# A change to a kernel

A Trainium2 kernel in raw Bass. Each change is traced through the code before it is run; then its result is given, and at the end why.

## The inputs

From the reference program:

~~~python
kernel_name = 'mk_adj_preln_d1_adj_512_03c6d8'
_drawn_inputs = setup_inputs
def setup_inputs(seed: int = 0):
    np.random.seed(seed)
    _w = jnp.asarray
    def _rec_inputs():
        import jax
        import jax.numpy as jnp
        _gk = jax.random.key(seed)
        x = 7.34e-05 + 1 * jax.random.normal(jax.random.fold_in(_gk, 1), (16, 1024, 512), jnp.float32)
        _w = (1.0 + jnp.arange(1024, dtype=jnp.float32)) ** -0.5
        _w = _w / _w.mean()
        _pij = jnp.clip(0.015625 * _w[:, None] * _w[None, :], 0.0, 1.0)
        _a = jax.random.uniform(jax.random.fold_in(_gk, 2), (1024, 1024)) < _pij
        _a = jnp.logical_or(_a, jnp.swapaxes(_a, -1, -2))
        _a = jnp.logical_or(_a, jnp.eye(1024, dtype=bool))
        _af = _a.astype(jnp.float32)
        adj = _af
        return x, adj
    x, adj = _rec_inputs()
    def _L0_gnn_setup():
        import jax, jax.numpy as jnp
        import numpy as np
        B, N, D, H = (16, 1025, 512, 8)
        LN_EPS = 1e-05
        def _make_mask(key, n):
            n_proto = n - 1
            adj = jax.random.bernoulli(key, 0.03, (n_proto, n_proto)).astype(jnp.float32)
            adj = jnp.clip(adj + adj.T + jnp.eye(n_proto, dtype=jnp.float32), 0.0, 1.0)
            mask = jnp.zeros((n, n), dtype=jnp.float32)
            mask = mask.at[0, :].set(1.0).at[:, 0].set(1.0)
            mask = mask.at[1:, 1:].set(adj)
            return mask
        key = jax.random.key(seed)
        ks = jax.random.split(key, 7)
        s = 1.0 / np.sqrt(D)
        return {'x': jax.random.normal(ks[0], (B, N, D), dtype=jnp.float32), 'w_qkv': jax.random.uniform(ks[1], (D, 3 * D), dtype=jnp.float32, minval=-s, maxval=s), 'w_proj': jax.random.uniform(ks[2], (D, D), dtype=jnp.float32, minval=-s, maxval=s), 'b_proj': jnp.zeros((D,), dtype=jnp.float32), 'ln_gamma': jnp.ones((D,), dtype=jnp.float32), 'ln_beta': jnp.zeros((D,), dtype=jnp.float32), 'attn_mask': _make_mask(ks[3], N)}
    _L0_gnn_all = _L0_gnn_setup()
    _L0_gnn_in = {k: v for k, v in _L0_gnn_all.items() if k in ('w_qkv', 'w_proj', 'b_proj', 'ln_gamma', 'ln_beta', )}
    del _L0_gnn_all
    return {
        "x": x,
        "adj": adj,
        "L0_gnn_w_qkv": _L0_gnn_in["w_qkv"],
        "L0_gnn_w_proj": _L0_gnn_in["w_proj"],
        "L0_gnn_b_proj": _L0_gnn_in["b_proj"],
        "L0_gnn_ln_gamma": _L0_gnn_in["ln_gamma"],
        "L0_gnn_ln_beta": _L0_gnn_in["ln_beta"],
    }
def setup_inputs(seed=0):
    import zlib
    import numpy as np
    out = dict(_drawn_inputs(seed))
    spreads = {'L0_gnn_b_proj': (0.0, 0.1), 'L0_gnn_ln_gamma': (1.0, 0.2), 'L0_gnn_ln_beta': (0.0, 0.1)}
    factors = {}
    for name, (base, spread) in spreads.items():
        noise = np.random.default_rng([zlib.crc32(name.encode()), seed]).standard_normal(out[name].shape)
        drawn = base * np.exp(spread * noise) if base else spread * noise
        out[name] = jnp.asarray(drawn.astype(out[name].dtype))
    for name, factor in factors.items():
        out[name] = (out[name] * factor).astype(out[name].dtype)
    return out
~~~

## The kernel

This version passes the check below.

~~~python
from contextlib import ExitStack
import numpy as np
import concourse.bass as bass
from concourse import mybir
P = 128
B, N, D = 16, 1024, 512
HEADS = 8
HD = D // HEADS
TILES = N // P
KT = D // P
PAIRS = HEADS // 2
STEPS = 2 * TILES
CHUNKS = TILES // 2
SLOTS = PAIRS * STEPS
HALF = N // 2
XRING = 4
F32 = mybir.dt.float32
F32R = mybir.dt.float32r
F16 = mybir.dt.float16
BF16 = mybir.dt.bfloat16
I32 = mybir.dt.int32
ALU = mybir.AluOpType
ACT = mybir.ActivationFunctionType
AX_X = mybir.AxisListType.X
RMAX = bass.bass_isa.ReduceOp.max
EPS = 1e-5
ATT_SCALE = float(HD) ** -0.5
MASKED = -1e30
HUGE = 3e38
H_SCALE_LOG2 = 8
W_TOP_LOG2 = 13
MANT = 23
def fill_slots():
    fill = {}
    for t in range(TILES):
        fill[2 * t + 1] = ("proj", t)
    for i, s in enumerate((2, 4, 8, 12)):
        fill[s] = ("qk", 1, i)
    for i, s in enumerate((2, 4, 8, 12)):
        fill[STEPS + s] = ("qk", 2, i)
    for i, s in enumerate((1, 5, 9, 13)):
        fill[STEPS + s] = ("v", 1, i)
    for i, s in enumerate((2, 6, 10, 14)):
        fill[2 * STEPS + s] = ("qk", 3, i)
    for t in range(TILES):
        fill[3 * STEPS + t] = ("ht", t)
    for i in range(4):
        fill[3 * STEPS + TILES + 2 * i] = ("qk", 0, i)
        fill[3 * STEPS + TILES + 2 * i + 1] = ("v", 0, i)
    return fill
FILL = fill_slots()
LN_AT = 3 * STEPS
PREPARE = [FILL[s] for s in range(LN_AT, SLOTS)]
def build(nc, x, adj, w_qkv, w_proj, b_proj, gamma, beta, out):
    x_tiles = x.rearrange("b (t p) d -> (b t) p d", p=P)
    out_tiles = out.rearrange("b (t p) d -> (b t) p d", p=P)
    with ExitStack() as ctx:
        def sb(name, shape, dt):
            return ctx.enter_context(nc.sbuf_tensor(name, shape, dt))
        def psum(name, shape, dt):
            return ctx.enter_context(nc.psum_tensor(name, shape, dt))
        def sem(name):
            return ctx.enter_context(nc.semaphore(name))
        mask = sb("mask", [P, TILES, N], BF16)
        w_hi = sb("w_hi", [P, KT, 3 * D], F16)
        w_lo = sb("w_lo", [P, KT, 3 * D], F16)
        w_out = sb("w_out", [P, KT, D], F32)
        bias_b = sb("bias_b", [P, D], F32)
        gamma_b = sb("gamma_b", [P, D], F32)
        beta_b = sb("beta_b", [P, D], F32)
        ident = sb("ident", [P, P], F32)
        ht_hi = sb("ht_hi", [P, KT, N], F16)
        ht_lo = sb("ht_lo", [P, KT, N], F16)
        q_st = sb("q_st", [P, 2, 2, N], F32R)
        k_st = sb("k_st", [P, 2, 2, N], F32R)
        k_sw = sb("k_sw", [P, 2, 2, N], F32R)
        v = sb("v", [P, 2, TILES, 2 * P], F32)
        probs = sb("probs", [P, 2, N], F32)
        pt = sb("pt", [P, 2, 2, TILES, 2 * P], F32)
        ot = sb("ot", [P, PAIRS, N], F32)
        xt = sb("xt", [P, XRING, D], F32)
        o_t = sb("o_t", [P, 2, D], F32)
        norm_t = sb("norm_t", [P, D], F32)
        neg_max = sb("neg_max", [P, 2], F32)
        row_sum = sb("row_sum", [P, 2], F32)
        inv_sum = sb("inv_sum", [P, 2], F32)
        x_st = sb("x_st", [P, 2, 6], F32)
        x_mv = sb("x_mv", [P, 2, 2], F32)
        x_aff = sb("x_aff", [P, 2, 4], F32)
        o_st = sb("o_st", [P, 2, 6], F32)
        o_mv = sb("o_mv", [P, 2, 2], F32)
        o_aff = sb("o_aff", [P, 2, 2], F32)
        minus_half = sb("minus_half", [P, 1], F32)
        minus_one = sb("minus_one", [P, 1], F32)
        eps = sb("eps", [P, 1], F32)
        w_amax = sb("w_amax", [P, 8], F32)
        w_exp = sb("w_exp", [P, 4], I32)
        w_stage = pt[:].rearrange("p a h t n -> p (a h t n)")[:, 0:KT * 3 * D].rearrange(
            "p (k n) -> p k n", k=KT)
        adj_stage = pt[:].rearrange("p a h t n -> p (a h t n)").rearrange("p (t n) -> p t n", t=TILES)
        w_abs = v[:].rearrange("p a t n -> p (a t n)")[:, 0:3 * D].bitcast(I32)
        ps_s = psum("ps_s", [P, 2, N], F32)
        ps_t = psum("ps_t", [P, 2, 4, P], F32)
        ps_o = psum("ps_o", [P, 2, 2 * P], F32)
        ps_f = psum("ps_f", [P, HALF], F32)
        x_loaded = [sem(f"x_loaded{r}") for r in range(XRING)]
        out_stored = [sem(f"out_stored{r}") for r in range(XRING)]
        k_swapped = [sem(f"k_swapped{i}") for i in range(4)]
        w_loaded = sem("w_loaded")
        adj_loaded = sem("adj_loaded")
        w_out_loaded = sem("w_out_loaded")
        bias_loaded = sem("bias_loaded")
        gamma_loaded = sem("gamma_loaded")
        beta_loaded = sem("beta_loaded")
        zeroed = sem("zeroed")
        ident_ready = sem("ident_ready")
        consts_ready = sem("consts_ready")
        w_prep = sem("w_prep")
        w_max_ready = sem("w_max_ready")
        w_ready = sem("w_ready")
        mask_ready = sem("mask_ready")
        scores_ready = sem("scores_ready")
        masked = sem("masked")
        exp_ready = sem("exp_ready")
        inverted = sem("inverted")
        probs_ready = sem("probs_ready")
        transposed = sem("transposed")
        pt_ready = sem("pt_ready")
        heads_ready = sem("heads_ready")
        ot_ready = sem("ot_ready")
        done = {k: sem(f"{k}_done") for k in ("ht", "qk", "v", "proj")}
        high = {k: sem(f"{k}_high") for k in ("ht", "qk")}
        read = {k: sem(f"{k}_read") for k in ("ht", "qk", "v", "proj")}
        x_stats = sem("x_stats")
        x_moments = sem("x_moments")
        x_var = sem("x_var")
        x_neg = sem("x_neg")
        x_dev = sem("x_dev")
        x_affine = sem("x_affine")
        h_ready = sem("h_ready")
        o_stats = sem("o_stats")
        o_moments = sem("o_moments")
        o_var = sem("o_var")
        o_dev = sem("o_dev")
        o_normed = sem("o_normed")
        x_plus_beta = sem("x_plus_beta")
        x_plus_o = sem("x_plus_o")
        o_gamma = sem("o_gamma")
        out_ready = sem("out_ready")
        carried = sem("carried")
        block = ctx.enter_context(nc.Block())
        def count(unit, b):
            if unit[0] == "proj":
                return (b - 1) * TILES + unit[1] + 1
            if unit[0] == "ht":
                return (b + 1) * TILES + unit[1] + 1
            ahead = 1 if unit[1] == 0 else 0
            if unit[0] == "qk":
                return ((b + ahead) * PAIRS + unit[1]) * 4 + unit[2] + 1
            return ((b + ahead) * 2 + unit[1]) * 4 + unit[2] + 1
        def units_of(b, first, last):
            return {s: u for s, u in FILL.items()
                    if not (first and u[0] == "proj") and not (last and s >= LN_AT)}
        def since(eng, signal, n):
            if isinstance(n, int) and n <= 0:
                return
            eng.wait_ge(signal, n)
        def carry_wait():
            nc.vector.sem_inc(carried, 1)
        def ln_load(b, t):
            if isinstance(b, int) and b == 0:
                return t // XRING + 1
            return 4 * b - 2 + t // XRING + 1
        def res_load(b, t):
            if isinstance(b, int) and b == B - 1:
                return 4 * b + 2 + t // XRING + 1
            return 4 * b + 4 + t // XRING + 1
        def stores(b, t):
            return 2 * b + t // XRING + 1
        def run(engine_loop, batch):
            batch(0, True, False)
            with engine_loop(1, B - 1) as b:
                batch(b, False, False)
            batch(B - 1, False, True)
        @block.sync
        def _(sp):
            def load_ln(b, t):
                r = t % XRING
                if t >= XRING:
                    sp.wait_ge(done["ht"], count(("ht", t - XRING), b - 1))
                elif not (isinstance(b, int) and b <= 1):
                    sp.wait_ge(out_stored[r], 16 * stores(b - 2, t + XRING))
                elif b == 1:
                    sp.wait_ge(done["ht"], count(("ht", t + XRING), -1))
                sp.dma_start(xt[:, r, :], x_tiles[b * TILES + t]).then_inc(x_loaded[r], 16)
            def load_res(b, t):
                r = t % XRING
                if t >= XRING or (isinstance(b, int) and b == B - 1):
                    before = stores(b, t - XRING) if t >= XRING else stores(b - 1, t + XRING)
                    sp.wait_ge(out_stored[r], 16 * before)
                else:
                    sp.wait_ge(done["ht"], count(("ht", t + XRING), b))
                sp.dma_start(xt[:, r, :], x_tiles[b * TILES + t]).then_inc(x_loaded[r], 16)
            def store(b, t):
                r = t % XRING
                sp.wait_ge(out_ready, b * TILES + t + 1)
                sp.dma_start(out_tiles[b * TILES + t], xt[:, r, :]).then_inc(out_stored[r], 16)
            def swap(unit, b):
                _, pair, i = unit
                a = pair % 2
                sp.wait_ge(read["qk"], count(unit, b))
                for side in range(2):
                    to = slice(side * HD, side * HD + HD)
                    fro = slice((1 - side) * HD, (1 - side) * HD + HD)
                    keys = slice(i * HALF, (i + 1) * HALF)
                    sp.dma_start(k_sw[to, a, :, keys].bitcast(F32),
                                 k_st[fro, a, :, keys].bitcast(F32)).then_inc(k_swapped[2 * i + side], 16)
            def batch(b, first, last):
                units = units_of(b, first, last)
                for s in range(SLOTS):
                    unit = units.get(s - 1)
                    if unit and unit[0] == "qk" and unit[2] < 2:
                        swap(unit, b)
                    if not first:
                        if s % 2 and 5 <= s < 5 + 2 * TILES:
                            store(b - 1, (s - 5) // 2)
                        for t in range(TILES):
                            if s == max(0, 2 * t - 3):
                                load_res(b - 1, t)
                    if not last and 0 <= s - (LN_AT - 3) < TILES:
                        load_ln(b + 1, s - (LN_AT - 3))
            for t in range(XRING):
                sp.dma_start(xt[:, t, :], x_tiles[t]).then_inc(x_loaded[t], 16)
            for row, tile, signal in ((b_proj, bias_b, bias_loaded), (gamma, gamma_b, gamma_loaded),
                                      (beta, beta_b, beta_loaded)):
                sp.dma_start(tile[:], row.rearrange("(a n) -> a n", a=1).broadcast_to([P, D])).then_inc(signal, 16)
            sp.dma_start(w_stage, w_qkv.rearrange("(k p) n -> p k n", p=P)).then_inc(w_loaded, 16)
            sp.wait_ge(w_ready, 2)
            sp.dma_start(adj_stage, adj.rearrange("(t p) n -> p t n", p=P)).then_inc(adj_loaded, 16)
            for t in range(XRING, TILES):
                load_ln(0, t)
            sp.dma_start(w_out[:], w_proj.rearrange("(k p) n -> p k n", p=P)).then_inc(w_out_loaded, 16)
            for unit in PREPARE:
                if unit[0] == "qk" and unit[2] < 2:
                    swap(unit, -1)
            run(sp.Fori, batch)
            for t in range(TILES):
                load_res(B - 1, t)
                if t >= 1:
                    store(B - 1, t - 1)
            store(B - 1, TILES - 1)
            for r in range(XRING):
                sp.wait_ge(out_stored[r], 16 * stores(B - 1, XRING + r))
        @block.tensor
        def _(pe):
            def scores(b, w, s):
                g = b * SLOTS + w * STEPS + s
                a, h, j = w % 2, s % 2, 2 * (s // 4) + s % 4 // 2
                if s == 0:
                    pe.wait_ge(read["qk"], (b * PAIRS + w) * 4 + 3)
                    for i in range(4):
                        pe.wait_ge(k_swapped[i], 16 * (b * PAIRS + w + 1))
                if s == STEPS // 2:
                    pe.wait_ge(read["qk"], (b * PAIRS + w) * 4 + 4)
                since(pe, exp_ready, g - 1)
                for n in range(2):
                    keys = slice(n * HALF, (n + 1) * HALF)
                    q = q_st[:, a, h, j * P:(j + 1) * P]
                    nc.tensor.matmul(ps_s[:, s % 2, keys], q, k_sw[:, a, h, keys], start=True, stop=False)
                    last = nc.tensor.matmul(ps_s[:, s % 2, keys], q, k_st[:, a, h, keys], start=False, stop=True)
                last.then_inc(scores_ready, 1)
            def transposes(g, parity):
                pe.wait_ge(probs_ready, g + 1)
                for half in range(2):
                    since(pe, pt_ready, 2 * g - 1 + half)
                    for i in range(4):
                        t = half * 4 + i
                        last = nc.tensor.transpose(ps_t[:, half, i, :], probs[:, parity, t * P:(t + 1) * P], ident[:])
                    last.then_inc(transposed, 1)
            def values(b, w, c):
                n = (b * PAIRS + w) * CHUNKS + c
                pe.wait_ge(pt_ready, 8 * (n + 1))
                since(pe, ot_ready, n - 1)
                if c == 0 and w % 2 == 0:
                    pe.wait_ge(read["v"], (b * 2 + w // 2 + 1) * 4)
                for t in range(TILES):
                    for h in range(2):
                        col = (w % 2) * P + h * HD
                        last = nc.tensor.matmul(ps_o[h * HD:(h + 1) * HD, c % 2, :], v[:, w // 2, t, col:col + HD],
                                                pt[:, c % 2, h, t, :], start=(t == 0), stop=(t == TILES - 1))
                last.then_inc(heads_ready, 1)
            def split_matmuls(dst, stationary, moving):
                n = 0
                for k in range(KT):
                    for sa, mo in ((0, 1), (1, 0), (0, 0)):
                        last = nc.tensor.matmul(dst, stationary(k, sa), moving(k, mo),
                                                start=(n == 0), stop=(n == 3 * KT - 1))
                        n += 1
                return last
            def do(unit, b, before):
                if before:
                    pe.wait_ge(read[before[0][0]], count(*before))
                kind = unit[0]
                w_, h_ = (w_hi, w_lo), (ht_hi, ht_lo)
                if kind == "proj":
                    t = unit[1]
                    pe.wait_ge(ot_ready, ((b - 1) * PAIRS + PAIRS - 1) * CHUNKS + t // 2 + 1)
                    for k in range(KT):
                        last = nc.tensor.matmul(ps_f[:], ot[:, k, t * P:(t + 1) * P], w_out[:, k, :],
                                                start=(k == 0), stop=(k == KT - 1))
                elif kind == "ht":
                    t = unit[1]
                    pe.wait_ge(h_ready, count(unit, b))
                    for k in range(KT):
                        last = nc.tensor.transpose(ps_f[:, k * P:(k + 1) * P],
                                                   xt[:, t % XRING, k * P:(k + 1) * P], ident[:])
                elif kind == "qk":
                    _, pair, i = unit
                    col = (D if i < 2 else 0) + pair * P
                    rows = slice(i % 2 * HALF, (i % 2 + 1) * HALF)
                    last = split_matmuls(ps_f[:], lambda k, part: w_[part][:, k, col:col + P],
                                         lambda k, part: h_[part][:, k, rows])
                else:
                    _, half, i = unit
                    col = 2 * D + half * 2 * P
                    for e in range(2):
                        rows = slice((2 * i + e) * P, (2 * i + e + 1) * P)
                        last = split_matmuls(ps_f[:, e * 2 * P:(e + 1) * 2 * P],
                                             lambda k, part: h_[part][:, k, rows],
                                             lambda k, part: w_[part][:, k, col:col + 2 * P])
                last.then_inc(done[kind], 1)
            def batch(b, first, last):
                units = units_of(b, first, last)
                before = (PREPARE[-1], b - 1)
                for s in range(SLOTS):
                    g = b * SLOTS + s
                    scores(b, s // STEPS, s % STEPS)
                    if s >= 2 or not first:
                        transposes(g - 2, s % 2)
                    if s % 4 == 2 and (s > 2 or not first):
                        c = s // 4 - 1
                        if c >= 0:
                            values(b, c // CHUNKS, c % CHUNKS)
                        else:
                            values(b - 1, PAIRS - 1, CHUNKS - 1)
                    if s in units:
                        do(units[s], b, before)
                        before = (units[s], b)
            pe.wait_ge(ident_ready, 1)
            before = None
            for unit in PREPARE:
                if unit == ("qk", 0, 0):
                    pe.wait_ge(w_ready, 2)
                do(unit, -1, before)
                before = (unit, -1)
            pe.wait_ge(w_out_loaded, 16)
            run(pe.Fori, batch)
            for g in range(B * SLOTS - 2, B * SLOTS):
                transposes(g, g % 2)
            values(B - 1, PAIRS - 1, CHUNKS - 1)
            before = (("qk", PAIRS - 1, 3), B - 1)
            for t in range(TILES):
                do(("proj", t), B, before)
                before = (("proj", t), B)
        @block.vector
        def _(dve):
            def normalise(g, parity):
                dve.wait_ge(exp_ready, g + 1)
                nc.vector.reciprocal(inv_sum[:, parity:parity + 1], row_sum[:, parity:parity + 1]).then_inc(inverted, 1)
                dve.wait_ge(inverted, g + 1)
                nc.vector.tensor_scalar(probs[:, parity, :], probs[:, parity, :], inv_sum[:, parity:parity + 1],
                                        None, ALU.mult).then_inc(probs_ready, 1)
            def mask_and_max(g, s):
                dve.wait_ge(scores_ready, g + 1)
                carry_wait()
                j = 2 * (s // 4) + s % 4 // 2
                nc.vector.tensor_tensor_reduce(ps_s[:, s % 2, :], ps_s[:, s % 2, :], mask[:, j, :], -ATT_SCALE,
                                               HUGE, ALU.add, ALU.min, neg_max[:, s % 2:s % 2 + 1]).then_inc(masked, 1)
            def take(unit, b):
                kind, n = unit[0], count(unit, b)
                dve.wait_ge(done[kind], n)
                if kind == "proj":
                    t = unit[1]
                    dve.wait_ge(x_plus_o, n)
                    nc.vector.tensor_tensor(o_t[:, t % 2, :], ps_f[:], bias_b[:], ALU.add).then_inc(read[kind], 1)
                    dve.wait_ge(read[kind], n)
                    nc.vector.bn_stats(o_st[:, t % 2, :], o_t[:, t % 2, :]).then_inc(o_stats, 1)
                    dve.wait_ge(o_stats, n)
                    carry_wait()
                    nc.vector.bn_aggr(o_mv[:, t % 2, :], o_st[:, t % 2, :]).then_inc(o_moments, 1)
                elif kind == "ht":
                    rows = slice(unit[1] * P, (unit[1] + 1) * P)
                    dve.wait_ge(high[kind], n)
                    nc.vector.scalar_tensor_tensor(
                        out=ht_lo[:, :, rows], in0=ps_f[:].rearrange("p (k n) -> p k n", k=KT),
                        scalar=2.0 ** H_SCALE_LOG2, in1=ht_hi[:, :, rows], op0=ALU.mult,
                        op1=ALU.subtract).then_inc(read[kind], 1)
                elif kind == "qk":
                    _, pair, i = unit
                    dst = k_st if i < 2 else q_st
                    rows = slice(i % 2 * HALF, (i % 2 + 1) * HALF)
                    dve.wait_ge(high[kind], n)
                    for h in range(2):
                        here = slice(h * HD, (h + 1) * HD)
                        there = slice((1 - h) * HD, (1 - h) * HD + HD)
                        last = nc.vector.scalar_tensor_tensor(
                            out=dst[there, pair % 2, h, rows], in0=ps_f[here, :], scalar=w_exp[here, 2:3].bitcast(F32),
                            in1=dst[here, pair % 2, h, rows].bitcast(F32), op0=ALU.mult, op1=ALU.subtract)
                    last.then_inc(read[kind], 1)
                else:
                    _, half, i = unit
                    nc.vector.tensor_scalar(v[:, half, 2 * i:2 * i + 2, :], ps_f[:].rearrange("p (e n) -> p e n", e=2),
                                            w_exp[:, 2:3].bitcast(F32), None, ALU.mult).then_inc(read[kind], 1)
            def standardise(b, t):
                n = b * TILES + t + 1
                dve.wait_ge(o_dev, n)
                since(dve, out_ready, n - 1)
                nc.vector.tensor_scalar(norm_t[:], o_t[:, t % 2, :], o_mv[:, t % 2, 0:1], o_aff[:, t % 2, 1:2],
                                        ALU.subtract, ALU.mult).then_inc(o_normed, 1)
            def x_statistics(b, t):
                n = b * TILES + t + 1
                dve.wait_ge(x_loaded[t % XRING], 16 * ln_load(b, t))
                since(dve, x_affine, n - 2)
                nc.vector.bn_stats(x_st[:, t % 2, :], xt[:, t % XRING, :]).then_inc(x_stats, 1)
                dve.wait_ge(x_stats, n)
                carry_wait()
                nc.vector.bn_aggr(x_mv[:, t % 2, :], x_st[:, t % 2, :]).then_inc(x_moments, 1)
            def batch(b, first, last):
                units = units_of(b, first, last)
                for s in range(SLOTS):
                    g = b * SLOTS + s
                    if s >= 1 or not first:
                        normalise(g - 1, (s - 1) % 2)
                    if s == 0:
                        take(PREPARE[-1], b - 1)
                    elif s - 1 in units:
                        take(units[s - 1], b)
                    mask_and_max(g, s % STEPS)
                    if not first and s % 2 and 3 <= s < 3 + 2 * TILES:
                        standardise(b - 1, (s - 3) // 2)
                    if not last and 0 <= s - (LN_AT - 2) < TILES:
                        x_statistics(b + 1, s - (LN_AT - 2))
            def power_of_two(step):
                nc.vector.tensor_scalar(w_exp[:, 0:1], w_amax[:, 5:6].bitcast(I32), 0x7F800000, None,
                                        ALU.bitwise_and).then_inc(w_prep, 1)
                dve.wait_ge(w_prep, step + 1)
                nc.vector.tensor_scalar(w_exp[:, 3:4], w_exp[:, 0:1], float(40 << MANT), None,
                                        ALU.max).then_inc(w_prep, 1)
                dve.wait_ge(w_prep, step + 2)
                nc.vector.tensor_scalar(w_exp[:, 1:2], w_exp[:, 3:4], -1.0, float((254 + W_TOP_LOG2) << MANT),
                                        ALU.mult, ALU.add).then_inc(w_prep, 1)
                nc.vector.tensor_scalar(w_exp[:, 2:3], w_exp[:, 3:4], float(-((W_TOP_LOG2 + H_SCALE_LOG2) << MANT)),
                                        None, ALU.add).then_inc(w_prep, 1)
                dve.wait_ge(w_prep, step + 4)
            for t in range(2):
                x_statistics(0, t)
            dve.wait_ge(w_loaded, 16)
            for k in range(KT):
                if k:
                    dve.wait_ge(w_prep, 2 * k)
                nc.vector.tensor_scalar(w_abs, w_stage[:, k, :].bitcast(I32), 0x7FFFFFFF, None,
                                        ALU.bitwise_and).then_inc(w_prep, 1)
                dve.wait_ge(w_prep, 2 * k + 1)
                nc.vector.tensor_reduce(w_amax[:, k:k + 1], w_abs.bitcast(F32), AX_X, ALU.max).then_inc(w_prep, 1)
            dve.wait_ge(w_prep, 2 * KT)
            nc.vector.tensor_reduce(w_amax[:, 4:5], w_amax[:, 0:KT], AX_X, ALU.max).then_inc(w_prep, 1)
            dve.wait_ge(w_max_ready, 1)
            power_of_two(2 * KT + 1)
            nc.vector.tensor_scalar(w_hi[:], w_stage, w_exp[:, 1:2].bitcast(F32), None, ALU.mult).then_inc(w_ready, 1)
            dve.wait_ge(w_ready, 1)
            nc.vector.scalar_tensor_tensor(
                out=w_lo[:].rearrange("p k n -> p (k n)"), in0=w_stage.rearrange("p k n -> p (k n)"),
                scalar=w_exp[:, 1:2].bitcast(F32), in1=w_hi[:].rearrange("p k n -> p (k n)"),
                op0=ALU.mult, op1=ALU.subtract).then_inc(w_ready, 1)
            for t in range(2, TILES):
                x_statistics(0, t)
                take(("ht", t - 2), -1)
            take(("ht", TILES - 2), -1)
            take(("ht", TILES - 1), -1)
            dve.wait_ge(adj_loaded, 16)
            nc.vector.tensor_scalar(mask[:], adj_stage, 0.0, MASKED, ALU.is_equal, ALU.mult).then_inc(mask_ready, 1)
            for unit in PREPARE[TILES:-1]:
                take(unit, -1)
            dve.wait_ge(mask_ready, 1)
            dve.wait_ge(bias_loaded, 16)
            run(dve.Fori, batch)
            normalise(B * SLOTS - 1, 1)
            for t in range(TILES + 1):
                if t < TILES:
                    if t >= 2:
                        dve.wait_ge(o_normed, (B - 1) * TILES + t - 1)
                    take(("proj", t), B)
                if t:
                    standardise(B - 1, t - 1)
        @block.scalar
        def _(act):
            def high_part(unit, b):
                kind, n = unit[0], count(unit, b)
                act.wait_ge(done[kind], n)
                if kind == "ht":
                    rows = slice(unit[1] * P, (unit[1] + 1) * P)
                    nc.scalar.activation(ht_hi[:, :, rows], ps_f[:].rearrange("p (k n) -> p k n", k=KT),
                                         ACT.Copy, scale=2.0 ** H_SCALE_LOG2).then_inc(high[kind], 1)
                else:
                    _, pair, i = unit
                    dst = k_st if i < 2 else q_st
                    rows = slice(i % 2 * HALF, (i % 2 + 1) * HALF)
                    for h in range(2):
                        here = slice(h * HD, (h + 1) * HD)
                        last = nc.scalar.activation(dst[here, pair % 2, h, rows], ps_f[here, :], ACT.Copy,
                                                    scale=w_exp[here, 2:3].bitcast(F32))
                    last.then_inc(high[kind], 1)
            def copy_transposed(g, s, n):
                if s % 4 == 0:
                    since(act, heads_ready, n - 1)
                h, c, col = s % 2, s // 4 % 2, s % 4 // 2 * P
                for half in range(2):
                    act.wait_ge(transposed, 2 * g + half + 1)
                    nc.scalar.activation(pt[:, c, h, half * 4:half * 4 + 4, col:col + P], ps_t[:, half, :, :],
                                         ACT.Copy).then_inc(pt_ready, 1)
            def copy_heads(b, w, c):
                act.wait_ge(heads_ready, (b * PAIRS + w) * CHUNKS + c + 1)
                nc.scalar.activation(ot[:, w, c * 2 * P:(c + 1) * 2 * P], ps_o[:, c % 2, :],
                                     ACT.Copy).then_inc(ot_ready, 1)
            def exponential(g, parity):
                act.wait_ge(masked, g + 1)
                since(act, transposed, 2 * (g - 1))
                nc.scalar.activation(probs[:, parity, :], ps_s[:, parity, :], ACT.Exp,
                                     bias=neg_max[:, parity:parity + 1], scale=-1.0,
                                     accum_out=row_sum[:, parity:parity + 1]).then_inc(exp_ready, 1)
            def relu_norm(b, t):
                act.wait_ge(x_affine, b * TILES + t + 1)
                nc.scalar.activation(xt[:, t % XRING, :], xt[:, t % XRING, :], ACT.Relu,
                                     bias=x_aff[:, t % 2, 3:4], scale=x_aff[:, t % 2, 1:2]).then_inc(h_ready, 1)
            def batch(b, first, last):
                units = units_of(b, first, last)
                for s in range(SLOTS):
                    g = b * SLOTS + s
                    if s - 1 in units and units[s - 1][0] in ("ht", "qk"):
                        high_part(units[s - 1], b)
                    if s % 4 == 3 and (s > 3 or not first):
                        c = s // 4 - 1
                        if c >= 0:
                            copy_heads(b, c // CHUNKS, c % CHUNKS)
                        else:
                            copy_heads(b - 1, PAIRS - 1, CHUNKS - 1)
                    if s >= 2 or not first:
                        copy_transposed(g - 2, (s - 2) % STEPS, b * (SLOTS // 4) + (s - 2) // 4)
                    exponential(g, s % 2)
                    if not last and 0 <= s - (LN_AT - 1) < TILES:
                        relu_norm(b + 1, s - (LN_AT - 1))
            for t in range(TILES):
                relu_norm(0, t)
                high_part(("ht", t), -1)
            for unit in PREPARE:
                if unit[0] == "qk":
                    high_part(unit, -1)
            run(act.Fori, batch)
            for g in range(B * SLOTS - 2, B * SLOTS):
                copy_transposed(g, g % STEPS, g // 4)
            copy_heads(B - 1, PAIRS - 1, CHUNKS - 1)
        @block.gpsimd
        def _(pool):
            def x_scale_and_shift(b, t):
                n, a = b * TILES + t + 1, t % 2
                pool.wait_ge(x_moments, n)
                since(pool, h_ready, n - 2)
                nc.gpsimd.tensor_tensor(x_aff[:, a, 0:1], x_mv[:, a, 1:2], eps[:], ALU.add).then_inc(x_var, 1)
                nc.gpsimd.tensor_tensor(x_aff[:, a, 2:3], x_mv[:, a, 0:1], minus_one[:], ALU.mult).then_inc(x_neg, 1)
                pool.wait_ge(x_var, n)
                nc.gpsimd.tensor_tensor(x_aff[:, a, 1:2], x_aff[:, a, 0:1], minus_half[:], ALU.pow).then_inc(x_dev, 1)
                pool.wait_ge(x_neg, n)
                pool.wait_ge(x_dev, n)
                nc.gpsimd.tensor_tensor(x_aff[:, a, 3:4], x_aff[:, a, 2:3], x_aff[:, a, 1:2],
                                        ALU.mult).then_inc(x_affine, 1)
            def add_beta(b, t):
                n, r = b * TILES + t + 1, t % XRING
                pool.wait_ge(x_loaded[r], 16 * res_load(b, t))
                nc.gpsimd.tensor_tensor(xt[:, r, :], xt[:, r, :], beta_b[:], ALU.add).then_inc(x_plus_beta, 1)
            def finish(b, t):
                n, r, a = b * TILES + t + 1, t % XRING, t % 2
                pool.wait_ge(o_moments, n)
                nc.gpsimd.tensor_tensor(o_aff[:, a, 0:1], o_mv[:, a, 1:2], eps[:], ALU.add).then_inc(o_var, 1)
                pool.wait_ge(o_var, n)
                nc.gpsimd.tensor_tensor(o_aff[:, a, 1:2], o_aff[:, a, 0:1], minus_half[:], ALU.pow).then_inc(o_dev, 1)
                pool.wait_ge(x_plus_beta, n)
                nc.gpsimd.tensor_tensor(xt[:, r, :], xt[:, r, :], o_t[:, a, :], ALU.add).then_inc(x_plus_o, 1)
                pool.wait_ge(o_normed, n)
                nc.gpsimd.tensor_tensor(norm_t[:], norm_t[:], gamma_b[:], ALU.mult).then_inc(o_gamma, 1)
                pool.wait_ge(o_gamma, n)
                pool.wait_ge(x_plus_o, n + 2)
                nc.gpsimd.tensor_tensor(xt[:, r, :], xt[:, r, :], norm_t[:], ALU.add).then_inc(out_ready, 1)
            def batch(b, first, last):
                if not first:
                    add_beta(b - 1, 0)
                    for t in range(TILES):
                        if t + 1 < TILES:
                            add_beta(b - 1, t + 1)
                        finish(b - 1, t)
                if not last:
                    for t in range(TILES):
                        x_scale_and_shift(b + 1, t)
            nc.gpsimd.memset(ident[:], 0.0).then_inc(zeroed, 1)
            for tile, value in ((minus_half, -0.5), (minus_one, -1.0), (eps, EPS)):
                nc.gpsimd.memset(tile[:], value).then_inc(consts_ready, 1)
            for a in range(2):
                nc.gpsimd.memset(o_t[:, a, :], 0.0).then_inc(x_plus_o, 1)
            pool.wait_ge(zeroed, 1)
            nc.gpsimd.affine_select(out=ident[:], in_=ident[:], compare_op=ALU.not_equal, fill=1.0, base=0,
                                    pattern=[[-1, P]], channel_multiplier=1).then_inc(ident_ready, 1)
            pool.wait_ge(consts_ready, 3)
            x_scale_and_shift(0, 0)
            x_scale_and_shift(0, 1)
            pool.wait_ge(w_prep, 2 * KT + 1)
            nc.gpsimd.partition_all_reduce(w_amax[:, 5:6], w_amax[:, 4:5], P, RMAX).then_inc(w_max_ready, 1)
            for t in range(2, TILES):
                x_scale_and_shift(0, t)
            pool.wait_ge(beta_loaded, 16)
            pool.wait_ge(gamma_loaded, 16)
            run(pool.Fori, batch)
            add_beta(B - 1, 0)
            for t in range(TILES):
                if t + 1 < TILES:
                    add_beta(B - 1, t + 1)
                finish(B - 1, t)
INPUTS = ("x", "adj", "L0_gnn_w_qkv", "L0_gnn_w_proj", "L0_gnn_b_proj", "L0_gnn_ln_gamma", "L0_gnn_ln_beta")
def kernel(**inputs):
    import concourse.bacc as bacc
    from concourse.bass_utils import run_bass_kernel_spmd
    nc = bacc.Bacc("TRN2", target_bir_lowering=False, num_devices=1)
    arrays, args = {}, []
    for name in INPUTS:
        a = np.ascontiguousarray(inputs[name])
        arrays[f"in_{name}"] = a
        args.append(nc.dram_tensor(f"in_{name}", a.shape, mybir.dt.from_np(a.dtype), kind="ExternalInput").ap())
    args.append(nc.dram_tensor("out", (B, N, D), F32, kind="ExternalOutput").ap())
    build(nc, *args)
    r = run_bass_kernel_spmd(nc, [arrays], core_ids=[0])
    return r.results[0]["out"]
~~~

## The check

Each version is built for the chip and then run in the instruction-level simulator with its race detector on. The run must end, and the outputs must be finite and agree with the reference within bounds. A version can fail by a data race, a semaphore race, a deadlock, NaN or inf, wrong values, a read of memory that it has not written, or a refusal by the build. The simulator fills memory that was never written with NaN and refuses most reads of bytes that still belong to an earlier tile.

## Change 1, to the kernel above

~~~diff
--- before.py
+++ after.py
@@ -30,27 +30,24 @@
 H_SCALE_LOG2 = 8
 W_TOP_LOG2 = 13
 MANT = 23
-def fill_slots():
-    fill = {}
-    for t in range(TILES):
-        fill[2 * t + 1] = ("proj", t)
-    for i, s in enumerate((2, 4, 8, 12)):
-        fill[s] = ("qk", 1, i)
-    for i, s in enumerate((2, 4, 8, 12)):
-        fill[STEPS + s] = ("qk", 2, i)
-    for i, s in enumerate((1, 5, 9, 13)):
-        fill[STEPS + s] = ("v", 1, i)
-    for i, s in enumerate((2, 6, 10, 14)):
-        fill[2 * STEPS + s] = ("qk", 3, i)
-    for t in range(TILES):
-        fill[3 * STEPS + t] = ("ht", t)
-    for i in range(4):
-        fill[3 * STEPS + TILES + 2 * i] = ("qk", 0, i)
-        fill[3 * STEPS + TILES + 2 * i + 1] = ("v", 0, i)
-    return fill
-FILL = fill_slots()
-LN_AT = 3 * STEPS
-PREPARE = [FILL[s] for s in range(LN_AT, SLOTS)]
+PROJ_AT = (1, 3, 6, 9, 11, 14, 17, 19)
+HT_AT = (43, 44, 45, 46, 48, 49, 51, 52)
+QK_AT = ((53, 55, 59, 62), (4, 8, 12, 21), (23, 25, 27, 33), (37, 39, 41, 42))
+V_AT = ((47, 50, 57, 61), (29, 31, 35, 36))
+FILL = {}
+for t in range(TILES):
+    FILL[PROJ_AT[t]] = ("proj", t)
+    FILL[HT_AT[t]] = ("ht", t)
+for n, slots in enumerate(QK_AT):
+    for i, s in enumerate(slots):
+        FILL[s] = ("qk", n, i)
+for n, slots in enumerate(V_AT):
+    for i, s in enumerate(slots):
+        FILL[s] = ("v", n, i)
+assert len(FILL) == 2 * TILES + 4 * (len(QK_AT) + len(V_AT))
+def for_next(unit):
+    return unit[0] == "ht" or unit[0] in ("qk", "v") and unit[1] == 0
+PREPARE = [FILL[s] for s in sorted(FILL) if for_next(FILL[s])]
 def build(nc, x, adj, w_qkv, w_proj, b_proj, gamma, beta, out):
     x_tiles = x.rearrange("b (t p) d -> (b t) p d", p=P)
     out_tiles = out.rearrange("b (t p) d -> (b t) p d", p=P)
@@ -160,7 +157,7 @@
             return ((b + ahead) * 2 + unit[1]) * 4 + unit[2] + 1
         def units_of(b, first, last):
             return {s: u for s, u in FILL.items()
-                    if not (first and u[0] == "proj") and not (last and s >= LN_AT)}
+                    if not (first and u[0] == "proj") and not (last and for_next(u))}
         def since(eng, signal, n):
             if isinstance(n, int) and n <= 0:
                 return
@@ -221,14 +218,14 @@
                     unit = units.get(s - 1)
                     if unit and unit[0] == "qk" and unit[2] < 2:
                         swap(unit, b)
-                    if not first:
-                        if s % 2 and 5 <= s < 5 + 2 * TILES:
-                            store(b - 1, (s - 5) // 2)
-                        for t in range(TILES):
-                            if s == max(0, 2 * t - 3):
-                                load_res(b - 1, t)
-                    if not last and 0 <= s - (LN_AT - 3) < TILES:
-                        load_ln(b + 1, s - (LN_AT - 3))
+                    for t in range(TILES):
+                        if not first and s == PROJ_AT[t] + 4:
+                            store(b - 1, t)
+                    for t in range(TILES):
+                        if not first and s == max(0, PROJ_AT[t] - 4):
+                            load_res(b - 1, t)
+                        if not last and s == HT_AT[t] - 4:
+                            load_ln(b + 1, t)
             for t in range(XRING):
                 sp.dma_start(xt[:, t, :], x_tiles[t]).then_inc(x_loaded[t], 16)
             for row, tile, signal in ((b_proj, bias_b, bias_loaded), (gamma, gamma_b, gamma_loaded),
@@ -277,18 +274,20 @@
                         t = half * 4 + i
                         last = nc.tensor.transpose(ps_t[:, half, i, :], probs[:, parity, t * P:(t + 1) * P], ident[:])
                     last.then_inc(transposed, 1)
-            def values(b, w, c):
+            def values(b, w, c, part):
                 n = (b * PAIRS + w) * CHUNKS + c
-                pe.wait_ge(pt_ready, 8 * (n + 1))
-                since(pe, ot_ready, n - 1)
-                if c == 0 and w % 2 == 0:
-                    pe.wait_ge(read["v"], (b * 2 + w // 2 + 1) * 4)
-                for t in range(TILES):
+                if part == 0:
+                    pe.wait_ge(pt_ready, 8 * (n + 1))
+                    since(pe, ot_ready, n - 1)
+                    if c == 0 and w % 2 == 0:
+                        pe.wait_ge(read["v"], (b * 2 + w // 2 + 1) * 4)
+                for t in (2 * part, 2 * part + 1):
                     for h in range(2):
                         col = (w % 2) * P + h * HD
                         last = nc.tensor.matmul(ps_o[h * HD:(h + 1) * HD, c % 2, :], v[:, w // 2, t, col:col + HD],
                                                 pt[:, c % 2, h, t, :], start=(t == 0), stop=(t == TILES - 1))
-                last.then_inc(heads_ready, 1)
+                if part == 3:
+                    last.then_inc(heads_ready, 1)
             def split_matmuls(dst, stationary, moving):
                 n = 0
                 for k in range(KT):
@@ -337,19 +336,18 @@
                     scores(b, s // STEPS, s % STEPS)
                     if s >= 2 or not first:
                         transposes(g - 2, s % 2)
-                    if s % 4 == 2 and (s > 2 or not first):
-                        c = s // 4 - 1
-                        if c >= 0:
-                            values(b, c // CHUNKS, c % CHUNKS)
-                        else:
-                            values(b - 1, PAIRS - 1, CHUNKS - 1)
+                    c, part = divmod(s - 6, 4)
+                    if c >= 0:
+                        values(b, c // CHUNKS, c % CHUNKS, part)
+                    elif not first:
+                        values(b - 1, PAIRS - 1, CHUNKS + c, part)
                     if s in units:
                         do(units[s], b, before)
                         before = (units[s], b)
             pe.wait_ge(ident_ready, 1)
             before = None
             for unit in PREPARE:
-                if unit == ("qk", 0, 0):
+                if unit == next(u for u in PREPARE if u[0] != "ht"):
                     pe.wait_ge(w_ready, 2)
                 do(unit, -1, before)
                 before = (unit, -1)
@@ -357,7 +355,10 @@
             run(pe.Fori, batch)
             for g in range(B * SLOTS - 2, B * SLOTS):
                 transposes(g, g % 2)
-            values(B - 1, PAIRS - 1, CHUNKS - 1)
+            for part in (2, 3):
+                values(B - 1, PAIRS - 1, CHUNKS - 2, part)
+            for part in range(4):
+                values(B - 1, PAIRS - 1, CHUNKS - 1, part)
             before = (("qk", PAIRS - 1, 3), B - 1)
             for t in range(TILES):
                 do(("proj", t), B, before)
@@ -429,17 +430,16 @@
                 units = units_of(b, first, last)
                 for s in range(SLOTS):
                     g = b * SLOTS + s
+                    if s - 1 in units:
+                        take(units[s - 1], b)
+                    mask_and_max(g, s % STEPS)
                     if s >= 1 or not first:
                         normalise(g - 1, (s - 1) % 2)
-                    if s == 0:
-                        take(PREPARE[-1], b - 1)
-                    elif s - 1 in units:
-                        take(units[s - 1], b)
-                    mask_and_max(g, s % STEPS)
-                    if not first and s % 2 and 3 <= s < 3 + 2 * TILES:
-                        standardise(b - 1, (s - 3) // 2)
-                    if not last and 0 <= s - (LN_AT - 2) < TILES:
-                        x_statistics(b + 1, s - (LN_AT - 2))
+                    for t in range(TILES):
+                        if not first and s == PROJ_AT[t] + 2:
+                            standardise(b - 1, t)
+                        if not last and s == HT_AT[t] - 2:
+                            x_statistics(b + 1, t)
             def power_of_two(step):
                 nc.vector.tensor_scalar(w_exp[:, 0:1], w_amax[:, 5:6].bitcast(I32), 0x7F800000, None,
                                         ALU.bitwise_and).then_inc(w_prep, 1)
@@ -479,8 +479,9 @@
             take(("ht", TILES - 1), -1)
             dve.wait_ge(adj_loaded, 16)
             nc.vector.tensor_scalar(mask[:], adj_stage, 0.0, MASKED, ALU.is_equal, ALU.mult).then_inc(mask_ready, 1)
-            for unit in PREPARE[TILES:-1]:
-                take(unit, -1)
+            for unit in PREPARE:
+                if unit[0] != "ht":
+                    take(unit, -1)
             dve.wait_ge(mask_ready, 1)
             dve.wait_ge(bias_loaded, 16)
             run(dve.Fori, batch)
@@ -538,17 +539,18 @@
                     g = b * SLOTS + s
                     if s - 1 in units and units[s - 1][0] in ("ht", "qk"):
                         high_part(units[s - 1], b)
-                    if s % 4 == 3 and (s > 3 or not first):
-                        c = s // 4 - 1
+                    if s % 4 == 2:
+                        c = (s - 10) // 4
                         if c >= 0:
                             copy_heads(b, c // CHUNKS, c % CHUNKS)
-                        else:
-                            copy_heads(b - 1, PAIRS - 1, CHUNKS - 1)
+                        elif not first:
+                            copy_heads(b - 1, PAIRS - 1, CHUNKS + c)
                     if s >= 2 or not first:
                         copy_transposed(g - 2, (s - 2) % STEPS, b * (SLOTS // 4) + (s - 2) // 4)
                     exponential(g, s % 2)
-                    if not last and 0 <= s - (LN_AT - 1) < TILES:
-                        relu_norm(b + 1, s - (LN_AT - 1))
+                    for t in range(TILES):
+                        if not last and s == HT_AT[t] - 1:
+                            relu_norm(b + 1, t)
             for t in range(TILES):
                 relu_norm(0, t)
                 high_part(("ht", t), -1)
@@ -558,7 +560,8 @@
             run(act.Fori, batch)
             for g in range(B * SLOTS - 2, B * SLOTS):
                 copy_transposed(g, g % STEPS, g // 4)
-            copy_heads(B - 1, PAIRS - 1, CHUNKS - 1)
+            for c in (CHUNKS - 2, CHUNKS - 1):
+                copy_heads(B - 1, PAIRS - 1, c)
         @block.gpsimd
         def _(pool):
             def x_scale_and_shift(b, t):
~~~

### Trace

1. The hunks, in order.
- `FILL` is rebuilt from `PROJ_AT`, `HT_AT`, `QK_AT`, `V_AT`. `PREPARE` becomes the `for_next` units sorted by slot, and `LN_AT` disappears.
- `units_of` filters the last batch by `for_next`.
- SP: stores, residual loads and LN loads on `xt` move to slots offset from `PROJ_AT` and `HT_AT`.
- PE: `values` is split into four parts over four slots (`ps_o`, `heads_ready`). The prologue waits on `w_ready` at the first non-ht unit. The tail runs the remaining parts.
- DVE: `take`, then `mask_and_max`, then `normalise`. The take of `PREPARE[-1]` at slot 0 is gone. The prologue takes the non-ht units of `PREPARE` after the mask.
- ACT: `copy_heads` moves to `s % 4 == 2` with `c = (s - 10) // 4`; `relu_norm` moves to `HT_AT[t] - 1`; the tail copies two chunks.

2. Are the slots distinct? Sorted, they run 1,3,4,6,8,9,11,12,14,17,19,21,23,25,27,29,31,33,35,36,37,39,41–53,55,57,59,61,62. That is 40 slots, and the assert wants 16+4*6=40. The largest is 62, taken at slot 63, so dropping the take at slot 0 loses nothing.

3. Do the new slots respect the data in a middle batch? QK1 i=0,1,2 sit at 4, 8, 12, before scores at slot 16; i=3 at 21 precedes slot 24. QK2 i=0,1,2 sit at 23, 25, 27, before slot 32, and i=3 at 33 precedes 40. QK3 at 37, 39, 41, 42 precedes 48. QK0 at 53–62 precedes the next slot 0. The last reader of the old `ht_hi` is QK3 at slot 42. ht 0 comes at 43, and its `done["ht"]` increment follows on PE, where the Trainium skill (TensorE) states that matmuls complete in program order. V0 i=0 at 47 needs tiles 0 and 1, taken by slot 45. These close.

4. `k_swapped` counts: each pair's scores wait for all four at slots 0, 16, 32, 48. The next pair's first swap follows units at slots 4, 23, 37, 53, and each swap waits `read["qk"]`, which follows those scores. No increment of a later swap can meet an earlier wait.

5. The `xt` ring: `load_res` runs at 0,0,2,5,7,10,13,15 and stores run at 5,7,10,13,15,18,21,23. Load 4 at slot 7 waits for store 0, issued at 5; load 7 at 15 waits for store 3, issued at 13. LN loads 4..7 at 44,45,47,48 wait for `done["ht"]` of tiles 0..3, produced at PE slots 43..46. SP does not block itself.

6. DVE order: at slot g, PE needs `normalise(g-2)` for `transposes(g-2)`. DVE issues it in its slot g-1, after `mask_and_max(g-1)`, which needs only `scores(g-1)`. Those scores need exp g-3. No cycle arises inside the batch.

7. `ps_o` under the split. The tensor `[P, 2, 2 * P]` in F32 is 2*256*4 = 2048 bytes, one bank holding both chunk parities. `values(n)` occupies slots 4n+6..4n+9, and `copy_heads(n)` stands at ACT slot 4n+10. PE slot 4n+10 issues `values(n+1, part 0)` after waiting `pt_ready >= 8(n+2)` and `ot_ready >= n`. The first is met by ACT slot 4n+9, the second by the copy of chunk n-1. Do scores or transposes of that slot order it? `exp_ready` and `probs_ready` reach only exp 4n+8, and `pt_ready` reaches ACT slot 4n+9. So PE writes the bank while ACT may read its other half, with nothing between them. The Trainium skill (PSUM page) calls that a bank collision whatever the columns. This is a fault inside the batches, reached only if the prologue ends.

8. The prologue on PE. `PREPARE` sorted by slot is ht0(43), ht1(44), ht2(45), ht3(46), v(0,0)(47), ht4(48), ht5(49), v(0,1)(50), ht6(51), ht7(52), then qk(0,0) and the rest. The loop does `do(unit, -1, before)`, and `do` starts with `pe.wait_ge(read[before[0][0]], count(*before))`.
- For v(0,0): `w_ready >= 2`, then `read["ht"] >= 4`.
- For ht4: `before = (("v",0,0), -1)`, so `read["v"] >= ((-1+1)*2+0)*4+0+1 = 1`.

9. The prologue on DVE. `w_ready` reaches 2, then `for t in range(2, TILES): x_statistics(0, t); take(("ht", t - 2), -1)`. Trips:
- t=2 takes ht0 with `done["ht"] >= 1`.
- t=5 takes ht3 with `done["ht"] >= 4`, so `read["ht"]` is 4.
- t=6 computes statistics 6, then takes ht4, which waits `done["ht"] >= 5`.

The only increments of `read["v"]` come from `take` of a v unit on DVE. The first of these is in `for unit in PREPARE: if unit[0] != "ht"`, after takes of ht4..ht7 and after the mask.

10. Can anything else raise either count? `done["ht"]` is incremented only by PE's `do` of an ht unit. After v(0,0), PE has given 4, and its fifth stands behind `read["v"] >= 1`. DVE stands at `done["ht"] >= 5`, possibly even earlier at `x_loaded` of t=6. That load waits `done["ht"] >= 3` for tile t-4=2 and is satisfied. ACT's `high_part(("ht",4))` waits for the same 5. Nobody breaks the cycle: PE waits for DVE's take of v(0,0), and DVE waits for PE's ht4.

11. Did the old order have this? There all eight ht units led `PREPARE`, matching the DVE prologue. The new sort interleaves v(0,0) and v(0,1), while the DVE prologue still takes every ht first.

12. Weighing. The prologue cycle between `read["v"] >= 1` and `done["ht"] >= 5` holds on every schedule and comes before the first batch. The `ps_o` bank conflict of step 7 lies behind it, since no `values` call is reached. The forecast is a hang during preparation of batch 0.

Verdict before the run: it deadlocks (chance of passing: 2 in 100).

### Result

The version deadlocked.

~~~text
DeadlockException: Deadlock detected!
simulate(): machine quiescent with 17 timeline(s) still parked — deadlock:
  core 0 I-11365: parked on SemWait { wait: SyncWait { sync_type: semaphore, id: 145, ant_name: Some("x_moments"), wait_mode: sem_ge_imm, wait_value: Some(8), wait_reg: None }, receive_overhead_ns: 8 }
  core 0 I-491: parked on SemWait { wait: SyncWait { sync_type: semaphore, id: 142, ant_name: Some("v_read"), wait_mode: sem_ge_imm, wait_value: Some(1), wait_reg: None }, receive_overhead_ns: 12 }
  core 0 I-6631: parked on SemWait { wait: SyncWait { sync_type: semaphore, id: 134, ant_name: Some("ht_done"), wait_mode: sem_ge_imm, wait_value: Some(5), wait_reg: None }, receive_overhead_ns: 11 }
  core 0 I-72: parked on SemWait { wait: SyncWait { sync_type: semaphore, id: 141, ant_name: Some("qk_read"), wait_mode: sem_ge_imm, wait_value: Some(1), wait_reg: None }, receive_overhead_ns: 0 }
  core 0 I-8932: parked on SemWait { wait: SyncWait { sync_type: semaphore, id: 134, ant_name: Some("ht_done"), wait_mode: sem_ge_imm, wait_value: Some(5), wait_reg: None }, receive_overhead_ns: 8 }
[cut]
~~~

## Trying a fix

Steps 8 to 10 found it: I-491 parked on `v_read` 1, I-6631 and I-8932 on `ht_done` 5. A repair must put every ht first in `PREPARE`, serving all engines at once. Step 7's `ps_o` collision needs values(n) to await copy n-1.

~~~diff
--- before.py
+++ after.py
@@ -48,5 +48,5 @@
 def for_next(unit):
     return unit[0] == "ht" or unit[0] in ("qk", "v") and unit[1] == 0
-PREPARE = [FILL[s] for s in sorted(FILL) if for_next(FILL[s])]
+PREPARE = [FILL[s] for s in sorted(FILL, key=lambda s: (FILL[s][0] != "ht", s)) if for_next(FILL[s])]
 def build(nc, x, adj, w_qkv, w_proj, b_proj, gamma, beta, out):
     x_tiles = x.rearrange("b (t p) d -> (b t) p d", p=P)
@@ -279,5 +279,5 @@
                 if part == 0:
                     pe.wait_ge(pt_ready, 8 * (n + 1))
-                    since(pe, ot_ready, n - 1)
+                    since(pe, ot_ready, n)
                     if c == 0 and w % 2 == 0:
                         pe.wait_ge(read["v"], (b * 2 + w // 2 + 1) * 4)
~~~

PE, DVE and ACT now all finish eight ht units before any v or qk unit, and `PREPARE[-1]` stays `("qk", 0, 3)`, so the first `before` holds. The stricter `ot_ready` wait at PE slot 4n+6 needs ACT's copy of chunk n-1 in slot 4n+6, whose `heads_ready` comes from PE slot 4n+5, so no cycle arises. The remaining risk is an ordering in the moved batch slots that the deadlock hid. Chance of passing: 85 in 100.

The patched version passed the check.

The run confirms that the prologue now ends; it was not run on a chip, and neither hunk was tested alone. The patch cures the cycle but gives up v(0,0) and v(0,1) between the ht units in the prologue, and the overlap of a copy with the next chunk's first part. "A repair must put every ht first" is false: DVE's prologue could follow `PREPARE` instead, with `x_statistics` kept ahead.

## Why change 1 failed

The rule comes from the code: two in-order streams that share one single buffer must handle its units in one order. Before the change all ht units led `PREPARE`, as they do in DVE's prologue. The cycle holds at any timing, so a chip would hang too (not run).

For `ps_o`, the PSUM page's rule is that two engines must not access one bank and quadrant at the same time, whatever the columns.

The trace in hindsight. The forecast was right, and steps 8 to 10 decided it.

The failing run leaves step 7 open, since no `values` call was reached. By the code it holds: `ot_ready >= n` covers only copies 0 to n-1, while PE starts chunk n+1 in the bank that ACT may be reading for chunk n. In the original, `copy_heads` at slot 4n+7 stood before the `pt_ready` increments of slot 4n+9 that PE awaited. The patched version removes the overlap by waiting `since(pe, ot_ready, n)`. Its pass does not show whether the check would have reported the collision, as no run had the prologue mended and the old wait kept.

To carry over. When a shared list of work units is re-sorted, expand the loops, the prologue included, of every engine that walks or hand-copies it, and compare the order in which the producer and the consumer that frees the single buffer handle the units.
